# A change to a kernel

A Trainium2 kernel in raw Bass. Each change is traced through the code before it is run; then its result is given, and at the end why.

## The inputs

The reference program's inputs, by name, type and shape:

~~~text
L0_attn_a_x: float32 [8, 256, 256]
L0_attn_a_q_a_w: float32 [192, 256]
L0_attn_a_q_b_w: float32 [2048, 192]
L0_attn_a_kv_a_w: float32 [128, 256]
L0_attn_a_kv_b_w: float32 [3072, 64]
L0_attn_a_o_w: float32 [256, 2048]
L0_attn_b_wq: float32 [256, 16, 128]
L0_attn_b_wk: float32 [256, 16, 128]
L0_attn_b_wv: float32 [256, 16, 128]
L0_attn_b_wo: float32 [16, 128, 256]
L0_ffn_Wg: float32 [8, 256, 256]
L0_ffn_Wu: float32 [8, 256, 256]
L0_ffn_Wd: float32 [8, 256, 256]
L0_ffn_Wr: float32 [256, 8]
L0_ffn_temperature: float32 [1]
~~~

## The kernel

This version passes the check below. Parts that the changes do not touch are left out, as marked.

~~~python
from contextlib import ExitStack
import concourse.bass as bass
from concourse import mybir
import numpy as np
ALU = mybir.AluOpType
ACT = mybir.ActivationFunctionType
AX = mybir.AxisListType.X
F32 = mybir.dt.float32
F32R = mybir.dt.float32r
P = 128
B, T, D = 8, 256, 256
N = B * T
NT = N // P
KD = D // P
G = 512
NG = N // G
TG = G // P
BG = G // T
H = 16
HP = H // 2
QR, KVR, ROT, NOPE, VD = 192, 64, 64, 64, 128
E, F = 8, 256
# ... lines 23 to 26 left out
A_PASS, A_K, A_ROT, A_V, A_O = 0, 256, 320, 576, 704
# ... lines 28 to 35 left out
    sem = lambda n: ctx.enter_context(nc.semaphore(f"{name}_{n}"))
# ... lines 37 to 56 left out
        ins = nc.vector.tensor_scalar(v.normed[:, i, :], c.x[:, s * TG + i, :], v.meanvar[:, s % 2, i, 0:1], v.rstd[:, s % 2, i:i + 1], ALU.subtract, ALU.mult)
# ... lines 58 to 74 left out
def matmul3(nc, out, left, right, start, stop):
    (lh, ll), (rh, rl) = left, right
    nc.tensor.matmul(out, ll, rh, start=start, stop=False)
    nc.tensor.matmul(out, lh, rl, start=False, stop=False)
    return nc.tensor.matmul(out, lh, rh, start=False, stop=stop)
def opening(nc, c, name, a, x, const, small, temperature, order, weights, stage, stage_in):
    with ExitStack() as ctx:
        sem = lambda n: ctx.enter_context(nc.semaphore(f"{name}_{n}"))
        sb = lambda n, s, d=F32: ctx.enter_context(nc.sbuf_tensor(f"{name}_{n}", s, d))
# ... lines 84 to 90 left out
        rope_read, swap_done, sin_done, rotated = sem("rope_read"), sem("swap_done"), sem("sin_done"), sem("rotated")
        keys_hi, keys_lo, turned, values_done = sem("keys_hi"), sem("keys_lo"), sem("turned"), sem("values_done")
        fold_ready, fold_hi = sem("fold_ready"), sem("fold_hi")
# ... lines 94 to 100 left out
        def _(sp):
# ... lines 102 to 113 left out
        def _(pe):
# ... lines 115 to 118 left out
            def project(s, parts):
                pe.wait_ge(norm.lo_done, KD * (s + 1))
                if s == 0:
                    pe.wait_ge(small_lo, 1)
                for m, out, read, count, ready in ((0, Q1, q1_lo, s, q1_ready), (1, Q2, q2_lo, s, q2_ready), (2, KEYS(s), swap_done, s - 1, keys_ready))[parts]:
                    after(pe, read, count)
                    col = slice(m * P, (m + 1) * P)
                    for k in range(KD):
                        ins = matmul3(nc, out, (c.sh[:, k, col], c.sl[:, k, col]), (c.xh[:, k, slot(s)], c.xl[:, k, slot(s)]), k == 0, k == KD - 1)
                    ins.then_inc(ready, 1)
# ... lines 129 to 150 left out
        def _(act):
# ... lines 152 to 164 left out
            def keys_values(s):
# ... lines 166 to 168 left out
                nc.scalar.copy(a.values[:, s * TG:(s + 1) * TG, :], TURNED(s).rearrange("p (t d) -> p t d", d=KVR)).then_inc(values_done, 1)
            norm_hi(nc, c, norm, act, 0, norm_banks)
            split_small()
            for s in range(NG):
                if s + 1 < NG:
                    norm_hi(nc, c, norm, act, s + 1, norm_banks)
                queries(s)
                if s >= 1:
# ... lines 177 to 183 stand in the diff
            def stats(s):
                dve.wait_ge(x_in[s], 16)
                norm_stats(nc, c, norm, dve, s)
            def split_small():
                dve.wait_ge(small_hi, 1)
                nc.vector.tensor_tensor(c.sl[:], small_in[:, :, 0:S_WR], c.sh[:].bitcast(F32), ALU.subtract)
                nc.vector.tensor_tensor(c.wr[:, :, E:2 * E], small_in[:, :, S_WR:S_WR + E], c.wr[:, :, 0:E].bitcast(F32), ALU.subtract).then_inc(small_lo, 1)
# ... lines 191 to 212 left out
                queries(s)
            dve.wait_ge(others_in, 32)
# ... lines 215 to 221 stand in the diff
        def _(pool):
            def rotate(s):
# ... lines 224 to 228 left out
                pool.wait_ge(rope_read, s + 1)
                nc.gpsimd.tensor_tensor(a.keys[64:128, slot(s)], a.keys[64:128, slot(s)], swapped[64:128, s % 2, :], ALU.add).then_inc(rotated, 1)
# ... lines 231 to 244 left out
def fold_product(nc, bank, stage, h):
    r = slice(64 * h, 64 * h + 64)
    for m in range(2):
        ins = nc.tensor.matmul(bank[:, m * KVR:(m + 1) * KVR], stage[r, A_PASS + m * P:A_PASS + (m + 1) * P], stage[r, A_K:A_K + KVR], start=True, stop=True)
    return ins
def fold_parts(bank, stage, w, h):
    rot = stage[:, A_ROT:A_ROT + 4 * ROT].rearrange("p (m h d) -> p m h d", m=2, h=2)
    return ((w[:, :, h, 0:KVR], bank[:, 0:2 * KVR].rearrange("p (m d) -> p m d", m=2)), (w[:, :, h, KVR:P], rot[:, :, h]))
def fold_upper(nc, bank, stage, wh, h):
    for upper, source in fold_parts(bank, stage, wh, h):
        ins = nc.scalar.copy(upper, source)
    return ins
def fold_lower(nc, bank, stage, wh, wl, h):
    for (upper, source), (lower, _) in zip(fold_parts(bank, stage, wh, h), fold_parts(bank, stage, wl, h)):
        ins = nc.vector.tensor_tensor(lower, source, upper.bitcast(F32), ALU.subtract)
    return ins
def fetch(sp, ahead):
    for buffer, source, signal in ahead:
# ... lines 263 to 276 left out
def after(engine, semaphore, count):
    if not isinstance(count, int) or count > 0:
        engine.wait_ge(semaphore, count)
PAIRS = 4
def moved(it, s, j, by):
    at = PAIRS * s + j + by
    return it + at // (PAIRS * NG), at // PAIRS % NG, at % PAIRS
def attention_a(nc, c, name, a, weights, stage, stage_in, norm, ahead):
    with ExitStack() as ctx:
# ... lines 286 to 292 stand in the diff
        negmax, total, inv = sb("negmax", [P, PAIRS, 2]), sb("total", [P, 2, TG, 2]), sb("inv", [P, TG, 2])
        probs = sb("probs", [P, PAIRS, 2, T])
# ... lines 295 to 304 stand in the diff
        S = lambda j: c.ps[:, j % 2, :]
        TURN = lambda u: c.ps[:, 2 + 4 * (u % 2), :]
# ... lines 307 to 313 stand in the diff
        turn_no = lambda it, s, j: (it * NG + s) * (PAIRS + 1) + j
        batch_head = lambda j: (j // 2, j % 2)
        norm_banks = [PROJ(0), PROJ(1)]
        block = ctx.enter_context(nc.Block())
# ... lines 318 to 355 stand in the diff
                if b == 0:
                    pe.wait_ge(q_lo, 2 * slot_no(it, s) + h + 1)
                after(pe, exp_done, g - 1)
# ... lines 359 to 362 left out
                ins.then_inc(scores_ready, 1)
# ... lines 364 to 380 left out
            def mix(it, s):
                n = slot_no(it, s)
                pe.wait_ge(taken, turn_no(it, s, PAIRS - 1) + 1)
                after(pe, mixed_done, n)
                for b in range(2):
                    for k in range(2):
# ... lines 387 to 393 stand in the diff
                    if s == 0:
                        pe.wait_ge(wo_lo, it + 1)
                if bank is OUT:
                    after(pe, out_added, 2 * n + i)
                else:
# ... lines 399 to 407 stand in the diff
                    scores(*moved(it, s, j, 2))
                turn(it, s, j)
# ... lines 410 to 457 stand in the diff
                if not (isinstance(n, int) and n == 0):
                    act.wait_ge(turned, turn_no(it, s, j) - PAIRS)
                after(act, inv_done, n - 1)
                for q in range(2):
                    ins = nc.scalar.activation(probs[:, j, q, :], S(j)[:, q * T:(q + 1) * T], ACT.Exp, bias=negmax[:, j, q:q + 1], accum_out=total[:, s % 2, 2 * b + q, h:h + 1])
                ins.then_inc(exp_done, 1)
            def take_turned(it, s, j):
                act.wait_ge(turned, turn_no(it, s, j) + 1)
                after(act, pv_done, slot_no(it, s))
                nc.scalar.copy(probsT[:, j].rearrange("p k t -> p (k t)"), TURN(s + j)).then_inc(taken, 1)
            def take_inverse(it, s):
                act.wait_ge(turned, turn_no(it, s, PAIRS) + 1)
                after(act, mixed_done, slot_no(it, s))
                nc.scalar.copy(spread[:], TURN(s + PAIRS)).then_inc(taken, 1)
            def mixed_hi(it, s):
                n = slot_no(it, s)
# ... lines 474 to 517 stand in the diff
                after(dve, q_lo, m - 1)
                after(dve, rotated, m - 1)
                times_table(nc.vector, c, raw[:, h, :], PROJ(h), ALL_ROWS, C_COSA)
            def rope_sines(it, s, h):
                times_table(nc.vector, c, swapped[64:96, h, :], PROJ(h)[96:128], slice(96, 128), C_SINA)
                times_table(nc.vector, c, swapped[96:128, h, :], PROJ(h)[64:96], slice(64, 96), C_SINA).then_inc(rope_read, 1)
            def row_max(it, s, j):
                dve.wait_ge(scores_ready, pair_no(it, s, j) + 1)
                nc.vector.tensor_reduce(negmax[:, j, :], S(j).rearrange("p (q t) -> p q t", q=2), AX, ALU.max, negate=True).then_inc(maxed, 1)
            def invert(it, s):
                n = slot_no(it, s)
                dve.wait_ge(exp_done, PAIRS * (n + 1))
                after(dve, wide_done, n)
                nc.vector.reciprocal(inv[:], total[:, s % 2]).then_inc(inv_done, 1)
            def normalise(it, s):
# ... lines 533 to 535 left out
                after(dve, mix_lo, n)
                nc.vector.tensor_tensor(mixed[:], MIX, spread[:], ALU.mult).then_inc(mixed_done, 1)
            def add_out(it, s, i, bank=OUT):
# ... lines 539 to 554 stand in the diff
                    nxt = moved(it, s, 0, 2 * PAIRS)[:2]
                    if j == 0:
                        rope(*nxt, 0)
                        rope_sines(*nxt, 0)
                    if j == 1:
# ... lines 560 to 571 stand in the diff
                    norm_rows(nc, c, norm, dve, s - 2)
                if last and s == 3 and j == 1:
                    norm_lo(nc, c, norm, dve, 0, norm_banks)
# ... lines 575 to 594 stand in the diff
            norm_lo(nc, c, norm, dve, 1, norm_banks)
            norm_rows(nc, c, norm, dve, NG - 2)
            add_out(HP - 1, NG - 1, 0, S(0))
# ... lines 598 to 601 left out
        def _(pool):
            def finish_queries(n, h):
# ... lines 604 to 610 left out
                nc.gpsimd.tensor_tensor(ql[:, n % 2, h, :], raw[:, h, :], qh[:, n % 2, h, :].bitcast(F32), ALU.subtract).then_inc(q_lo, 1)
                pool.wait_ge(q_lo, 2 * n + h + 1)
            def widen(n):
                pool.wait_ge(inv_done, n + 1)
                after(pool, turned, (PAIRS + 1) * n)
                nc.gpsimd.tensor_copy(wide[:], inv[:].unsqueeze(3).to_broadcast([P, TG, 2, KVR])).then_inc(wide_done, 1)
                pool.wait_ge(wide_done, n + 1)
            def mixed_lo(n):
# ... lines 619 to 624 stand in the diff
            for n in range(HP * NG):
# ... lines 626 to 631 left out
                    finish_queries(n + 2, 1)
# ... lines 633 to 638 stand in the diff
def attention_b(nc, c, name, w_qkv, w_out, stage, wo_stage, stage_in, wo_in, own_norm, norm, ahead):
    W = T + P
    with ExitStack() as ctx:
        sem = lambda n: ctx.enter_context(nc.semaphore(f"{name}_{n}"))
        sb = lambda n, s, d=F32: ctx.enter_context(nc.sbuf_tensor(f"{name}_{n}", s, d))
        wh, wl = sb("wh", [P, 3, KD, 2 * P], F32R), sb("wl", [P, 3, KD, 2 * P], F32R)
        woh, wol = sb("woh", [P, 2, D], F32R), sb("wol", [P, 2, D], F32R)
# ... lines 646 to 659 stand in the diff
        PROJ = lambda i: c.ps[:, 3 + i % 2, :]
        MIX = lambda h: c.ps[:, 5 + h, :]
        OUT = c.ps[:, 7, :]
        span = [slice(0, P), slice(P, W)]
# ... lines 664 to 666 left out
        slot_no = lambda it, s: it * NG + s
        pair_no = lambda it, s, j: (it * NG + s) * PAIRS + j
# ... lines 669 to 672 left out
        def _(sp):
# ... lines 674 to 680 left out
        def _(pe):
            def project(it, s, i):
                n = slot_no(it, s)
                if i == 0 and s == 0:
                    pe.wait_ge(w_lo, 2 * it + 1)
                if i >= 2:
                    pe.wait_ge(rope_read, 4 * n + i - 1)
                    pe.wait_ge(swap_done, 4 * n + i - 1)
                else:
                    after(pe, values_done, 2 * n + i - 1)
                col = slice((i // 2) * P, (i // 2) * P + P)
                g = slice(s * G, (s + 1) * G)
                for k in range(KD):
                    ins = matmul3(nc, PROJ(i), (wh[:, i % 2, k, col], wl[:, i % 2, k, col]), (c.xh[:, k, g], c.xl[:, k, g]), k == 0, k == KD - 1)
                ins.then_inc(proj_ready, 1)
            def project_values(it, s, i):
# ... lines 697 to 701 left out
                for t in range(2):
                    tok = slice(s * G + (2 * i + t) * P, s * G + (2 * i + t + 1) * P)
# ... lines 704 to 706 left out
            def scores(it, s, j):
                g = pair_no(it, s, j)
                h, b = j // 2, j % 2
                if b == 0:
                    pe.wait_ge(rotated, 4 * slot_no(it, s) + 2 * h + 2)
                after(pe, maxed, g - 1)
                for q in range(2):
                    ins = nc.tensor.matmul(S(j)[:, span[q]], qk[:, s % 2, 2 * h, b * T + q * P:b * T + (q + 1) * P], qk[:, s % 2, 2 * h + 1, b * T:b * T + (q + 1) * P], start=True, stop=True)
# ... lines 715 to 721 stand in the diff
                ins.then_inc(turned, 1)
            def mix(it, s, j):
                n, g = slot_no(it, s), pair_no(it, s, j)
# ... lines 725 to 728 left out
                if b == 0:
                    after(pe, mix_lo, 2 * n + h - 1)
                out = MIX(h)[:, b * T:(b + 1) * T]
# ... lines 732 to 751 stand in the diff
                if not (last and s == NG - 1 and j >= 2):
                    scores(*moved(it, s, j, 2))
                turn(it, s, j)
                if not (first and s == 0 and j == 0):
                    mix(*moved(it, s, j, -1))
                nxt = moved(it, s, 0, PAIRS)[:2]
                if j == 0 and not (last and s == NG - 1):
                    project(*nxt, 2)
# ... lines 760 to 770 stand in the diff
            def head_pair(it):
                for s in range(NG):
                    for j in range(PAIRS):
                        step(it, s, j)
# ... lines 775 to 787 left out
            head_pair(0)
            with pe.Fori(1, HP - 1) as it:
# ... lines 790 to 799 stand in the diff
            def split_hi(it, part):
                act.wait_ge(stage_in, 16 * (it + 1))
                if part == 0:
                    after(act, proj_ready, 4 * NG * it)
                else:
                    after(act, vproj_ready, 2 * NG * it)
# ... lines 806 to 812 stand in the diff
                act.wait_ge(rope_read, m + 1)
                after(act, rotated, m - 1)
                swap_b(nc, PROJ(i), swapped[:, i % 2, :]).then_inc(swap_done, 1)
            def exps(it, s, j):
                g = pair_no(it, s, j)
                act.wait_ge(maxed, g + 1)
# ... lines 819 to 821 left out
            def take_turned(it, s, j):
# ... lines 823 to 825 left out
                nc.scalar.copy(probsT[:, j % 2, :], TURN).then_inc(probsT_done, 1)
            def take_values(it, s, i):
                n = slot_no(it, s)
                act.wait_ge(vproj_ready, 2 * n + i + 1)
                after(act, pv_done, PAIRS * (n - 1))
                nc.scalar.copy(values[:, s % 2, 2 * i:2 * i + 2, :], PROJ(i).rearrange("p (t d) -> p t d", t=2)).then_inc(values_done, 1)
# ... lines 832 to 838 stand in the diff
                take_turned(it, s, j)
                if not (last and s == NG - 1 and j >= 2):
                    exps(*moved(it, s, j, 2))
                if j == 0 and not (first and s == 0):
                    mixed_hi(*moved(it, s, 0, -PAIRS)[:2], 1)
                if j == 0 and not (last and s == NG - 1):
                    swap(*moved(it, s, 0, PAIRS)[:2], 2)
                    swap(*moved(it, s, 0, PAIRS)[:2], 3)
                if j == 2:
                    mixed_hi(it, s, 0)
                if j in (1, 2) and not (last and s == NG - 1):
                    take_values(*moved(it, s, 0, PAIRS)[:2], j - 1)
                if j == 3 and not (last and s >= NG - 2):
                    swap(*moved(it, s, 0, 2 * PAIRS)[:2], 0)
# ... lines 853 to 859 stand in the diff
            def head_pair(it):
                for s in range(NG):
                    for j in range(PAIRS):
                        step(it, s, j)
# ... lines 864 to 885 left out
        def _(dve):
# ... lines 887 to 892 left out
            def rope(it, s, i):
                m = 4 * slot_no(it, s) + i
                dve.wait_ge(proj_ready, m + 1)
                times_table(nc.vector, c, qk[:, s % 2, i, :], PROJ(i), ALL_ROWS, C_COSB).then_inc(rope_read, 1)
            def row_max(it, s, j):
                g = pair_no(it, s, j)
                after(dve, turned, g - PAIRS + 1)
                dve.wait_ge(scores_ready, g + 1)
                for q in range(2):
# ... lines 902 to 933 stand in the diff
                        rope(*moved(it, s, 0, PAIRS)[:2], 3)
# ... lines 935 to 940 left out
                if j == 3:
                    mixed_lo(it, s, 0)
                    if last and s >= 2:
                        norm_rows(nc, c, norm, dve, s - 2)
# ... lines 945 to 958 stand in the diff
                    for j in range(PAIRS):
                        step(it, s, j)
# ... lines 961 to 970 left out
            rope(0, 1, 0)
# ... lines 972 to 987 stand in the diff
        def _(pool):
# ... lines 989 to 1003 left out
def experts(nc, c, name, weights, stage, stage_in, own_norm, ahead=(), norm=None, result=None):
    with ExitStack() as ctx:
        sem = lambda n: ctx.enter_context(nc.semaphore(f"{name}_{n}"))
        sb = lambda n, s, d=F32: ctx.enter_context(nc.sbuf_tensor(f"{name}_{n}", s, d))
# ... lines 1008 to 1015 left out
        wh, wl = sb("wh", [P, 2, 3, KD, F], F32R), sb("wl", [P, 2, 3, KD, F], F32R)
# ... lines 1017 to 1021 left out
        out_ready, out_added, stored = sem("out_ready"), sem("out_added"), sem("stored")
        GATE = lambda m: c.ps[:, 2 * m, :]
        UP = lambda m: c.ps[:, 2 * m + 1, :]
        OUT = lambda i: c.ps[:, 4 + i, :].rearrange("p (t d) -> p t d", d=D)
# ... lines 1026 to 1032 left out
        def _(sp):
# ... lines 1034 to 1046 left out
        if norm:
            @block.gpsimd
            def _(pool):
# ... lines 1050 to 1052 left out
        def _(pe):
# ... lines 1054 to 1162 left out
        def _(dve):
            done = [0]
            def step(ins):
                done[0] += 1
                ins.then_inc(chained, 1)
                dve.wait_ge(chained, done[0])
# ... lines 1169 to 1226 left out
            def add_out(it, e, s):
                n = 8 * it + 4 * e + s
                if s == 0:
                    dve.wait_ge(col_done, 2 * it + e + 1)
                for i in range(2):
                    dve.wait_ge(out_ready, 2 * n + i + 1)
                    for t in range(2):
                        at = s * TG + 2 * i + t
                        ins = nc.vector.scalar_tensor_tensor(out=c.x[:, at, :], in0=OUT(i)[:, t, :], scalar=col[:, e, at:at + 1], in1=c.x[:, at, :], op0=ALU.mult, op1=ALU.add)
                    ins.then_inc(out_added, 1)
# ... lines 1237 to 1276 left out
def hybrid_kernel(nc, x, const, order, small, temperature, wa, wb_qkv, wb_out, wf, out):
    with ExitStack() as ctx:
        sb = lambda n, s, d=F32: ctx.enter_context(nc.sbuf_tensor(n, s, d))
# ... lines 1280 to 1295 left out
        stored = [ctx.enter_context(nc.semaphore(f"stored_{s}")) for s in range(NG)]
# ... lines 1297 to 1300 left out
        c.ps = ctx.enter_context(nc.psum_tensor("ps", [P, 8, 512], F32))
        with ExitStack() as inner:
            sa = lambda n, s, d=F32: inner.enter_context(nc.sbuf_tensor(n, s, d))
# ... lines 1304 to 1310 stand in the diff
        experts(nc, c, "f1", wf, f_stage, f1_in, norm2, ahead=[(b_stage[:], wb_qkv[0], b_in), (bo_stage[:], wb_out[0], bo_in)], norm=norm3)
        attention_b(nc, c, "ab", wb_qkv, wb_out, b_stage, bo_stage, b_in, bo_in, norm3, norm4, [(f_stage[:, e], wf[e], f2_in[e]) for e in range(2)])
        experts(nc, c, "f2", wf, f_stage, f2_in, norm4, result=(out.rearrange("(t p) d -> p t d", p=P), stored))
def constants():
# ... lines 1315 to 1323 left out
    half = 64
    freqs = np.power(np.float32(10000.0), -np.arange(half, dtype=np.float32) / half).astype(np.float32)
    rad = (pos[None, :] * freqs[:, None]).astype(np.float32)
    mult = np.float32((1.0 / 128.0) ** 0.5)
# ... lines 1328 to 1375 left out
~~~

## The check

Each version is built for the chip and then run in the instruction-level simulator with its race detector on. The run must end, and the outputs must be finite and agree with the reference within bounds. A version can fail by a data race, a semaphore race, a deadlock, NaN or inf, wrong values, a read of memory that it has not written, or a refusal by the build. The simulator fills memory that was never written with NaN and refuses most reads of bytes that still belong to an earlier tile.

## Change 1, to the kernel above

~~~diff
--- before.py
+++ after.py
@@ -177,7 +177,7 @@
                     keys_values(s - 1)
             for h, bank in ((0, Q1), (1, Q2)):
                 act.wait_ge(fold_ready, h + 1)
-                fold_upper(nc, bank, stage, a.wh, h).then_inc(fold_hi, 1)
+                fold_upper(nc, bank, stage, a.wh[:, 0], h).then_inc(fold_hi, 1)
             keys_values(NG - 1)
         @block.vector
         def _(dve):
@@ -215,7 +215,7 @@
             nc.vector.reciprocal(c.inv_temperature[:], c.temperature[:])
             for h, bank in ((0, Q1), (1, Q2)):
                 dve.wait_ge(fold_hi, h + 1)
-                fold_lower(nc, bank, stage, a.wh, a.wl, h)
+                fold_lower(nc, bank, stage, a.wh[:, 0], a.wl[:, 0], h)
             dve.wait_ge(keys_hi, NG)
             keys_lo_parts(nc.vector, c, a, slot(NG - 1))
         @block.gpsimd
@@ -286,7 +286,7 @@
         sem = lambda n: ctx.enter_context(nc.semaphore(f"{name}_{n}"))
         sb = lambda n, s, d=F32: ctx.enter_context(nc.sbuf_tensor(f"{name}_{n}", s, d))
         wh, wl = a.wh, a.wl
-        woh, wol = sb("woh", [P, D], F32R), sb("wol", [P, D], F32R)
+        woh, wol = sb("woh", [P, 2, D], F32R), sb("wol", [P, 2, D], F32R)
         raw = sb("raw", [P, 2, G])
         qh, ql = sb("qh", [P, 2, 2, G], F32R), sb("ql", [P, 2, 2, G], F32R)
         swapped = sb("swapped", [P, 2, G])
@@ -295,10 +295,9 @@
         probsT = sb("probsT", [P, PAIRS, 2, T])
         wide, spread, mixed = sb("wide", [P, TG, 2, KVR]), sb("spread", [P, G]), sb("mixed", [P, G])
         mh, ml = sb("mh", [P, 2, G], F32R), sb("ml", [P, 2, G], F32R)
-        fold_ready, fold_hi, fold_lo = sem("fold_ready"), sem("fold_hi"), sem("fold_lo")
+        fold_ready, fold_hi, fold_lo, fold_rest = sem("fold_ready"), sem("fold_hi"), sem("fold_lo"), sem("fold_rest")
         wo_ready, wo_hi, wo_lo = sem("wo_ready"), sem("wo_hi"), sem("wo_lo")
         proj_ready, rope_read, rotated, q_hi, q_lo = sem("proj_ready"), sem("rope_read"), sem("rotated"), sem("q_hi"), sem("q_lo")
-        outputs_in = sem("outputs_in")
         scores_ready, maxed, exp_done, inv_done, wide_done, mixed_done = sem("scores_ready"), sem("maxed"), sem("exp_done"), sem("inv_done"), sem("wide_done"), sem("mixed_done")
         turned, taken, pv_done, mix_hi, mix_lo = sem("turned"), sem("taken"), sem("pv_done"), sem("mix_hi"), sem("mix_lo")
         out_ready, out_added = sem("out_ready"), sem("out_added")
@@ -307,7 +306,6 @@
         PROJ = lambda h: c.ps[:, 3 + h, :]
         MIX = c.ps[:, 5, :]
         OUT = c.ps[:, 7, :]
-        folded_out = OUT[:, 0:D]
         LAST = (HP - 1, NG - 1, PAIRS - 1)
         slot_no = lambda it, s: it * NG + s
         pair_no = lambda it, s, j: (it * NG + s) * PAIRS + j
@@ -318,38 +316,38 @@
         @block.sync
         def _(sp):
             fetch(sp, ahead)
-            sp.dma_start(stage[:, 0:A_V], weights[1][:, 0:A_V]).then_inc(stage_in, 16)
-            sp.wait_ge(wo_ready, 1)
-            sp.dma_start(stage[:, A_V:], weights[1][:, A_V:]).then_inc(outputs_in, 16)
-            with sp.Fori(2, HP) as it:
-                sp.wait_ge(fold_lo, 2 * it - 2)
-                sp.dma_start(stage[:, 0:A_V], weights[bass.ds(it, 1)].squeeze(0)[:, 0:A_V]).then_inc(stage_in, 16)
+            for it in range(1, HP):
                 sp.wait_ge(wo_ready, it)
-                sp.dma_start(stage[:, A_V:], weights[bass.ds(it, 1)].squeeze(0)[:, A_V:]).then_inc(outputs_in, 16)
+                after(sp, fold_rest, it - 1)
+                sp.dma_start(stage[:], weights[it]).then_inc(stage_in, 16)
         @block.tensor
         def _(pe):
-            def fold_query(it, h):
-                if h == 0:
-                    pe.wait_ge(stage_in, 16 * (it + 1))
-                after(pe, rope_read, 2 * NG * it + h - 1)
-                fold_product(nc, PROJ(h), stage, h).then_inc(fold_ready, 1)
-            def fold_output(it):
-                after(pe, out_added, 2 * NG * it)
-                after(pe, outputs_in, 16 * it)
+            def fold_query(it):
+                pe.wait_ge(stage_in, 16 * (it + 1))
+                pe.wait_ge(rope_read, 2 * slot_no(it - 1, 2) + 1)
                 for h in range(2):
-                    ins = nc.tensor.matmul(folded_out[64 * h:64 * h + 64], stage[:, A_V + h * KVR:A_V + (h + 1) * KVR], stage[:, A_O + h * D:A_O + (h + 1) * D], start=True, stop=True)
+                    ins = fold_product(nc, PROJ(0)[:, h * P:(h + 1) * P], stage, h)
+                ins.then_inc(fold_ready, 1)
+            def fold_output(it, bank):
+                for h in range(2):
+                    ins = nc.tensor.matmul(bank[64 * h:64 * h + 64, 0:D], stage[:, A_V + h * KVR:A_V + (h + 1) * KVR], stage[:, A_O + h * D:A_O + (h + 1) * D], start=True, stop=True)
                 ins.then_inc(wo_ready, 1)
-            def project(it, s, h):
+            def project(it, s, h, half):
                 if s == 0:
-                    after(pe, fold_lo, 2 * it + h - 1)
+                    after(pe, fold_lo, it)
+                    after(pe, fold_rest, it)
+                    if h == 0:
+                        after(pe, wo_lo, it + 1)
+                if s == NG - 1 and h == 0 and not (isinstance(it, int) and it == HP - 1):
+                    pe.wait_ge(fold_lo, it + 1)
                 after(pe, rope_read, 2 * slot_no(it, s) + h - 1)
                 g = slice(s * G, (s + 1) * G)
                 out = PROJ(h)
-                nc.tensor.matmul(out, wl[:, 0, h, :], a.q1h[:, g], start=True, stop=False)
-                nc.tensor.matmul(out, wh[:, 0, h, :], a.q1l[:, g], start=False, stop=False)
-                nc.tensor.matmul(out, wl[:, 1, h, :], a.q2[:, g], start=False, stop=False)
-                nc.tensor.matmul(out, wh[:, 1, h, :], a.q2[:, g], start=False, stop=False)
-                nc.tensor.matmul(out, wh[:, 0, h, :], a.q1h[:, g], start=False, stop=True).then_inc(proj_ready, 1)
+                nc.tensor.matmul(out, wl[:, half, 0, h, :], a.q1h[:, g], start=True, stop=False)
+                nc.tensor.matmul(out, wh[:, half, 0, h, :], a.q1l[:, g], start=False, stop=False)
+                nc.tensor.matmul(out, wl[:, half, 1, h, :], a.q2[:, g], start=False, stop=False)
+                nc.tensor.matmul(out, wh[:, half, 1, h, :], a.q2[:, g], start=False, stop=False)
+                nc.tensor.matmul(out, wh[:, half, 0, h, :], a.q1h[:, g], start=False, stop=True).then_inc(proj_ready, 1)
             def scores(it, s, j):
                 g = pair_no(it, s, j)
                 b, h = batch_head(j)
@@ -387,7 +385,7 @@
                         for h in range(2):
                             ins = nc.tensor.matmul(MIX[64 * h:64 * h + 64, b * T:(b + 1) * T], a.values[:, s * TG + b * 2 + k, :], probsT[:, 2 * b + h, k, :], start=(k == 0), stop=(k == 1))
                 ins.then_inc(pv_done, 1)
-            def output(it, s, i, bank=OUT):
+            def output(it, s, i, half, bank=OUT):
                 n = slot_no(it, s)
                 if i == 0:
                     pe.wait_ge(mix_lo, n + 1)
@@ -399,9 +397,9 @@
                     pe.wait_ge(exp_done, PAIRS * NG * HP)
                 for t in range(2):
                     tok = slice((2 * i + t) * P, (2 * i + t + 1) * P)
-                    ins = matmul3(nc, bank[:, t * D:(t + 1) * D], (mh[:, s % 2, tok], ml[:, s % 2, tok]), (woh[:], wol[:]), True, True)
+                    ins = matmul3(nc, bank[:, t * D:(t + 1) * D], (mh[:, s % 2, tok], ml[:, s % 2, tok]), (woh[:, half, :], wol[:, half, :]), True, True)
                 ins.then_inc(out_ready, 1)
-            def step(it, s, j):
+            def step(it, half, s, j):
                 first, last = it == 0 if isinstance(it, int) else False, it == HP - 1 if isinstance(it, int) else False
                 ahead = not (last and s == NG - 1 and j >= 2)
                 if ahead and j < PAIRS - 1:
@@ -410,48 +408,53 @@
                 if ahead and j == PAIRS - 1:
                     scores(*moved(it, s, j, 2))
                 if j in (0, 1) and not (last and s >= NG - 2):
-                    project(*moved(it, s, 0, 2 * PAIRS)[:2], j)
+                    project(*moved(it, s, 0, 2 * PAIRS)[:2], j, half if s < NG - 2 else 1 - half)
                 if j == 0 and not (first and s <= 1):
-                    output(*moved(it, s, 0, -2 * PAIRS)[:2], 1)
-                if j == 2 and not (first and s == 0):
-                    output(*moved(it, s, 0, -PAIRS)[:2], 0)
-                if s == 1 and j >= 2 and not last:
-                    fold_query(it + 1, j - 2)
-                if s == 1 and j == 1:
-                    fold_output(it)
+                    output(*moved(it, s, 0, -2 * PAIRS)[:2], 1, half if s >= 2 else 1 - half)
+                if j == 3 and not (first and s == 0):
+                    output(*moved(it, s, 0, -PAIRS)[:2], 0, half if s >= 1 else 1 - half)
+                if s == 0 and j == 2 and not last:
+                    fold_query(it + 1)
+                if s == 1 and j == 2 and not last:
+                    pe.wait_ge(rope_read, 2 * slot_no(it, NG - 1) + 1)
+                    fold_output(it + 1, PROJ(0))
                 if j == PAIRS - 1:
                     mix(it, s)
                     turn_inverse(it, s)
                 if last and s == 3 and j == 0:
                     pe.wait_ge(rope_read, 2 * NG * HP)
                     norm_turn(nc, c, norm, pe, 0, norm_banks)
-            def head_pair(it):
+            def head_pair(it, half):
                 for s in range(NG):
                     for j in range(PAIRS):
-                        step(it, s, j)
-            project(0, 0, 0)
-            project(0, 0, 1)
-            project(0, 1, 0)
-            project(0, 1, 1)
+                        step(it, half, s, j)
+            pe.wait_ge(stage_in, 16)
+            fold_output(0, OUT)
+            for s in range(2):
+                for h in range(2):
+                    project(0, s, h, 0)
             scores(0, 0, 0)
             scores(0, 0, 1)
-            head_pair(0)
-            with pe.Fori(1, HP - 1) as it:
-                head_pair(it)
-            head_pair(HP - 1)
-            output(HP - 1, NG - 2, 1)
+            head_pair(0, 0)
+            with pe.Fori(0, HP // 2 - 1) as two:
+                head_pair(2 * two + 1, 1)
+                head_pair(2 * two + 2, 0)
+            head_pair(HP - 1, 1)
+            output(HP - 1, NG - 2, 1, 1)
             norm_turn(nc, c, norm, pe, 1, norm_banks)
-            output(HP - 1, NG - 1, 0, S(0))
-            output(HP - 1, NG - 1, 1, S(1))
+            output(HP - 1, NG - 1, 0, 1, S(0))
+            output(HP - 1, NG - 1, 1, 1, S(1))
             norm_turn(nc, c, norm, pe, 2, norm_banks)
         @block.scalar
         def _(act):
-            def fold_query(it, h):
-                act.wait_ge(fold_ready, 2 * it + h - 1)
-                fold_upper(nc, PROJ(h), stage, wh, h).then_inc(fold_hi, 1)
-            def fold_output(it):
+            def fold_query(it, half):
+                act.wait_ge(fold_ready, it)
+                for h in range(2):
+                    ins = fold_upper(nc, PROJ(0)[:, h * P:(h + 1) * P], stage, wh[:, half], h)
+                ins.then_inc(fold_hi, 1)
+            def fold_output(it, half, bank):
                 act.wait_ge(wo_ready, it + 1)
-                nc.scalar.copy(woh[:], folded_out).then_inc(wo_hi, 1)
+                nc.scalar.copy(woh[:, half, :], bank[:, 0:D]).then_inc(wo_hi, 1)
             def exps(it, s, j):
                 n, (b, h) = slot_no(it, s), batch_head(j)
                 act.wait_ge(maxed, pair_no(it, s, j) + 1)
@@ -474,44 +477,47 @@
                 act.wait_ge(mixed_done, n + 1)
                 after(act, out_ready, 2 * (n - 1))
                 nc.scalar.copy(mh[:, s % 2, :], mixed[:]).then_inc(mix_hi, 1)
-            def step(it, s, j):
+            def step(it, half, s, j):
                 first, last = it == 0 if isinstance(it, int) else False, it == HP - 1 if isinstance(it, int) else False
                 take_turned(it, s, j)
+                if s == 0 and j == 3 and not last:
+                    fold_query(it + 1, 1 - half)
+                if s == 1 and j == 3 and not last:
+                    fold_output(it + 1, 1 - half, PROJ(0))
                 if not (last and s == NG - 1 and j >= 2):
                     exps(*moved(it, s, j, 2))
                 if j == 0 and not (first and s == 0):
                     mixed_hi(*moved(it, s, 0, -PAIRS)[:2])
                 if j == PAIRS - 1:
                     take_inverse(it, s)
-                if s == 1 and j == 3 and not last:
-                    fold_query(it + 1, 0)
-                if s == 2 and j == 0 and not last:
-                    fold_query(it + 1, 1)
                 if last and s == 3 and j == 0:
                     norm_hi(nc, c, norm, act, 0, norm_banks)
-                if j == 1 and s == 1:
-                    fold_output(it)
-            def head_pair(it):
+            def head_pair(it, half):
                 for s in range(NG):
                     for j in range(PAIRS):
-                        step(it, s, j)
+                        step(it, half, s, j)
+            fold_output(0, 0, OUT)
             exps(0, 0, 0)
             exps(0, 0, 1)
-            head_pair(0)
-            with act.Fori(1, HP - 1) as it:
-                head_pair(it)
-            head_pair(HP - 1)
+            head_pair(0, 0)
+            with act.Fori(0, HP // 2 - 1) as two:
+                head_pair(2 * two + 1, 1)
+                head_pair(2 * two + 2, 0)
+            head_pair(HP - 1, 1)
             mixed_hi(HP - 1, NG - 1)
             for s in range(1, NG - 1):
                 norm_hi(nc, c, norm, act, s, norm_banks)
         @block.vector
         def _(dve):
-            def fold_query(it, h):
-                dve.wait_ge(fold_hi, 2 * it + h - 1)
-                fold_lower(nc, PROJ(h), stage, wh, wl, h).then_inc(fold_lo, 1)
-            def fold_output(it):
+            def fold_query(it, half):
+                dve.wait_ge(fold_hi, it)
+                for h in range(2):
+                    (upper, source), _ = fold_parts(PROJ(0)[:, h * P:(h + 1) * P], stage, wh[:, half], h)
+                    ins = nc.vector.tensor_tensor(wl[:, half, :, h, 0:KVR], source, upper.bitcast(F32), ALU.subtract)
+                ins.then_inc(fold_lo, 1)
+            def fold_output(it, half, bank):
                 dve.wait_ge(wo_hi, it + 1)
-                nc.vector.tensor_tensor(wol[:], folded_out, woh[:].bitcast(F32), ALU.subtract).then_inc(wo_lo, 1)
+                nc.vector.tensor_tensor(wol[:, half, :], bank[:, 0:D], woh[:, half, :].bitcast(F32), ALU.subtract).then_inc(wo_lo, 1)
             def rope(it, s, h):
                 m = 2 * slot_no(it, s) + h
                 dve.wait_ge(proj_ready, m + 1)
@@ -539,16 +545,16 @@
                 dve.wait_ge(out_ready, 2 * slot_no(it, s) + i + 1)
                 t = s * TG + 2 * i
                 nc.vector.tensor_tensor(c.x[:, t:t + 2, :], bank.rearrange("p (t d) -> p t d", d=D), c.x[:, t:t + 2, :], ALU.add).then_inc(out_added, 1)
-            def step(it, s, j):
+            def step(it, half, s, j):
                 first, last = it == 0 if isinstance(it, int) else False, it == HP - 1 if isinstance(it, int) else False
                 if not (last and s == NG - 1 and j >= 2):
                     row_max(*moved(it, s, j, 2))
+                if j == 0 and not (first and s <= 1):
+                    add_out(*moved(it, s, 0, -2 * PAIRS)[:2], 0)
                 if j == 0 and not (first and s == 0):
                     normalise(*moved(it, s, 0, -PAIRS)[:2])
                 if j == 1 and not (first and s <= 1):
                     add_out(*moved(it, s, 0, -2 * PAIRS)[:2], 1)
-                if j == 3 and not (first and s == 0):
-                    add_out(*moved(it, s, 0, -PAIRS)[:2], 0)
                 if j == 2:
                     invert(it, s)
                 if not (last and s >= NG - 2):
@@ -560,12 +566,10 @@
                         rope(*nxt, 1)
                     if j == 2:
                         rope_sines(*nxt, 1)
+                if s == 0 and j == 3 and not last:
+                    fold_query(it + 1, 1 - half)
                 if s == 1 and j == 3 and not last:
-                    fold_query(it + 1, 0)
-                if s == 2 and j == 0 and not last:
-                    fold_query(it + 1, 1)
-                if s == 1 and j == 1:
-                    fold_output(it)
+                    fold_output(it + 1, 1 - half, PROJ(0))
                 if last and s >= 2 and j == 2:
                     normalise_stats(s - 2)
                 if last and s >= 2 and j == 3:
@@ -575,20 +579,23 @@
             def normalise_stats(s):
                 dve.wait_ge(out_added, 2 * slot_no(HP - 1, s) + 2)
                 norm_stats(nc, c, norm, dve, s)
-            def head_pair(it):
+            def head_pair(it, half):
                 for s in range(NG):
                     for j in range(PAIRS):
-                        step(it, s, j)
+                        step(it, half, s, j)
+            fold_output(0, 0, OUT)
             for s in range(2):
                 for h in range(2):
                     rope(0, s, h)
                     rope_sines(0, s, h)
             row_max(0, 0, 0)
             row_max(0, 0, 1)
-            head_pair(0)
-            with dve.Fori(1, HP - 1) as it:
-                head_pair(it)
-            head_pair(HP - 1)
+            head_pair(0, 0)
+            with dve.Fori(0, HP // 2 - 1) as two:
+                head_pair(2 * two + 1, 1)
+                head_pair(2 * two + 2, 0)
+            head_pair(HP - 1, 1)
+            add_out(HP - 1, NG - 2, 0)
             normalise(HP - 1, NG - 1)
             add_out(HP - 1, NG - 2, 1)
             normalise_stats(NG - 2)
@@ -619,6 +626,11 @@
                 pool.wait_ge(mix_hi, n + 1)
                 nc.gpsimd.tensor_tensor(ml[:, n % 2, :], mixed[:], mh[:, n % 2, :].bitcast(F32), ALU.subtract).then_inc(mix_lo, 1)
                 pool.wait_ge(mix_lo, n + 1)
+            def fold_rest_parts(it):
+                pool.wait_ge(fold_hi, it)
+                rot = stage[:, A_ROT:A_ROT + 4 * ROT].rearrange("p (m h d) -> p m h d", m=2, h=2)
+                nc.gpsimd.tensor_tensor(wl[:, it % 2, :, :, KVR:P], rot, wh[:, it % 2, :, :, KVR:P].bitcast(F32), ALU.subtract).then_inc(fold_rest, 1)
+                pool.wait_ge(fold_rest, it)
             for n in range(2):
                 for h in range(2):
                     finish_queries(n, h)
@@ -633,6 +645,8 @@
                 else:
                     norm_rstd(nc, c, norm, pool, n + 2 - HP * NG)
                     pool.wait_ge(norm.rstd_done, n + 3 - HP * NG)
+                if n % NG == 0 and n < (HP - 1) * NG:
+                    fold_rest_parts(n // NG + 1)
             mixed_lo(HP * NG - 1)
             for s in range(2, NG):
                 norm_rstd(nc, c, norm, pool, s)
@@ -646,14 +660,15 @@
         qk = sb("qk", [P, 2, 4, G])
         swapped = sb("swapped", [P, 2, G])
         values = sb("values", [P, 2, TG, 2 * P])
-        negmax, total, inv = (sb(n, [P, PAIRS, 2]) for n in ("negmax", "total", "inv"))
+        negmax, total = (sb(n, [P, PAIRS, 2]) for n in ("negmax", "total"))
+        inv = sb("inv", [P, NG, PAIRS, 2])
         probs, probsT = sb("probs", [P, PAIRS, W]), sb("probsT", [P, 2, W])
         mh, ml = sb("mh", [P, 2, 2, G], F32R), sb("ml", [P, 2, 2, G], F32R)
         w_hi, w_lo, wo_hi, wo_lo = sem("w_hi"), sem("w_lo"), sem("wo_hi"), sem("wo_lo")
         proj_ready, rope_read, rotated, values_done = sem("proj_ready"), sem("rope_read"), sem("rotated"), sem("values_done")
-        scores_ready, maxed, exp_done, inv_done, scaled = sem("scores_ready"), sem("maxed"), sem("exp_done"), sem("inv_done"), sem("scaled")
+        scores_ready, maxed, exp_done, inv_done = sem("scores_ready"), sem("maxed"), sem("exp_done"), sem("inv_done")
         turned, probsT_done, pv_done, mix_hi, mix_lo = sem("turned"), sem("probsT_done"), sem("pv_done"), sem("mix_hi"), sem("mix_lo")
-        vproj_ready, out_ready, out_added = sem("vproj_ready"), sem("out_ready"), sem("out_added")
+        vproj_ready, out_ready, half_added, out_added = sem("vproj_ready"), sem("out_ready"), sem("half_added"), sem("out_added")
         swap_done, sin_done = sem("swap_done"), sem("sin_done")
         S = lambda j: c.ps[:, j % 2, :]
         TURN = c.ps[:, 2, 0:W]
@@ -715,7 +730,7 @@
                 ins.then_inc(scores_ready, 1)
             def turn(it, s, j):
                 g = pair_no(it, s, j)
-                pe.wait_ge(scaled, g + 1)
+                pe.wait_ge(exp_done, g + 1)
                 after(pe, probsT_done, g)
                 for i in range(3):
                     ins = nc.tensor.transpose(TURN[:, i * P:(i + 1) * P], probs[:, j, i * P:(i + 1) * P], c.ident)
@@ -732,20 +747,18 @@
                 v = lambda k: values[:, s % 2, 2 * b + k, h * P:(h + 1) * P]
                 nc.tensor.matmul(out, v(0), probsT[:, j % 2, 0:T], start=True, stop=False)
                 nc.tensor.matmul(out[:, P:T], v(1), probsT[:, j % 2, T:W], start=False, stop=True).then_inc(pv_done, 1)
-            def output(it, s, i, bank=OUT):
+            def output(it, s, t, bank=OUT, before=1):
                 n = slot_no(it, s)
-                if i == 0:
+                if t == 0:
                     pe.wait_ge(mix_lo, 2 * n + 2)
                     if s == 0:
                         pe.wait_ge(wo_lo, it + 1)
-                if bank is OUT:
-                    after(pe, out_added, 2 * n + i)
-                else:
+                if bank is not OUT:
                     pe.wait_ge(exp_done, PAIRS * NG * HP)
-                for t in range(2):
-                    tok = slice((2 * i + t) * P, (2 * i + t + 1) * P)
-                    for h in range(2):
-                        ins = matmul3(nc, bank[:, t * D:(t + 1) * D], (mh[:, s % 2, h, tok], ml[:, s % 2, h, tok]), (woh[:, h, :], wol[:, h, :]), h == 0, h == 1)
+                after(pe, out_added, TG * n + t + 1 - before)
+                tok = slice(t * P, (t + 1) * P)
+                for h in range(2):
+                    ins = matmul3(nc, bank[:, h * D:(h + 1) * D], (mh[:, s % 2, h, tok], ml[:, s % 2, h, tok]), (woh[:, h, :], wol[:, h, :]), True, True)
                 ins.then_inc(out_ready, 1)
             def step(it, s, j):
                 first, last = it == 0 if isinstance(it, int) else False, it == HP - 1 if isinstance(it, int) else False
@@ -760,11 +773,15 @@
                     project(*nxt, 3)
                 if j in (1, 2) and not (last and s == NG - 1):
                     project_values(*nxt, j - 1)
-                if j >= 2 and not (first and s == 0) and not (last and s == NG - 1 and j == 3):
+                if j >= 2 and not (first and s == 0):
                     output(*moved(it, s, 0, -PAIRS)[:2], j - 2)
+                if j == 0 and not (first and s <= 1):
+                    output(*moved(it, s, 0, -2 * PAIRS)[:2], 3)
                 if j == 3 and not (last and s >= NG - 2):
                     project(*moved(it, s, 0, 2 * PAIRS)[:2], 0)
                     project(*moved(it, s, 0, 2 * PAIRS)[:2], 1)
+                if j == 3 and not (first and s == 0):
+                    output(*moved(it, s, 0, -PAIRS)[:2], 2)
                 if last and s == 3 and j == 0:
                     pe.wait_ge(values_done, 2 * NG * HP)
                     norm_turn(nc, c, norm, pe, 0, norm_banks)
@@ -790,10 +807,12 @@
                 head_pair(it)
             head_pair(HP - 1)
             mix(*LAST)
-            output(HP - 1, NG - 2, 1)
+            output(HP - 1, NG - 2, 3, S(0), 3)
             norm_turn(nc, c, norm, pe, 1, norm_banks)
-            output(HP - 1, NG - 1, 0, S(0))
-            output(HP - 1, NG - 1, 1, S(1))
+            output(HP - 1, NG - 1, 0, S(1), 3)
+            output(HP - 1, NG - 1, 1, OUT, 3)
+            output(HP - 1, NG - 1, 2, S(0), 3)
+            output(HP - 1, NG - 1, 3, S(1), 3)
             norm_turn(nc, c, norm, pe, 2, norm_banks)
         @block.scalar
         def _(act):
@@ -806,7 +825,7 @@
                 nc.scalar.copy(flat(wh[:, parts[part]]), flat(stage[:, parts[part]])).then_inc(w_hi, 1)
             def split_wo(it):
                 act.wait_ge(wo_in, 16 * (it + 1))
-                after(act, out_ready, 2 * NG * it)
+                after(act, out_ready, TG * NG * it)
                 nc.scalar.copy(woh[:], wo_stage[:]).then_inc(wo_hi, 1)
             def swap(it, s, i):
                 m = 4 * slot_no(it, s) + i
@@ -832,7 +851,7 @@
             def mixed_hi(it, s, h):
                 n = slot_no(it, s)
                 act.wait_ge(pv_done, PAIRS * n + 2 * h + 2)
-                after(act, out_ready, 2 * (n - 1))
+                after(act, out_ready, TG * (n - 1))
                 nc.scalar.copy(mh[:, s % 2, h, :], MIX(h)).then_inc(mix_hi, 1)
             def step(it, s, j):
                 first, last = it == 0 if isinstance(it, int) else False, it == HP - 1 if isinstance(it, int) else False
@@ -853,7 +872,7 @@
                     swap(*moved(it, s, 0, 2 * PAIRS)[:2], 1)
                 if s == NG - 2 and not last and j in (1, 3):
                     split_hi(it + 1, j // 2)
-                if s == 0 and j == 3:
+                if s == 1 and j == 0:
                     split_wo(it)
                 if last and s == 3 and j == 0:
                     norm_hi(nc, c, norm, act, 0, norm_banks)
@@ -902,32 +921,31 @@
                     mask = c.const[:, C_MASK + (1 - q) * P:C_MASK + 2 * P]
                     ins = nc.vector.tensor_tensor_reduce(out=probs[:, j, span[q]], in0=S(j)[:, span[q]], in1=mask, scale=-1.0, scalar=3e38, op0=ALU.add, op1=ALU.min, accum_out=negmax[:, j, q:q + 1])
                 ins.then_inc(maxed, 1)
-            def scale(it, s, j):
-                g = pair_no(it, s, j)
-                dve.wait_ge(exp_done, g + 1)
-                nc.vector.reciprocal(inv[:, j, :], total[:, j, :]).then_inc(inv_done, 1)
-                dve.wait_ge(inv_done, g + 1)
-                for q in range(2):
-                    ins = nc.vector.tensor_scalar(probs[:, j, span[q]], probs[:, j, span[q]], inv[:, j, q:q + 1], None, ALU.mult)
-                ins.then_inc(scaled, 1)
+            def invert(it, s, j):
+                dve.wait_ge(exp_done, pair_no(it, s, j) + 1)
+                nc.vector.reciprocal(inv[:, s, j, :], total[:, j, :]).then_inc(inv_done, 1)
             def mixed_lo(it, s, h):
                 n = slot_no(it, s)
                 dve.wait_ge(mix_hi, 2 * n + h + 1)
                 nc.vector.tensor_tensor(ml[:, s % 2, h, :], MIX(h), mh[:, s % 2, h, :].bitcast(F32), ALU.subtract).then_inc(mix_lo, 1)
-            def add_out(it, s, i, bank=OUT):
-                dve.wait_ge(out_ready, 2 * slot_no(it, s) + i + 1)
-                t = s * TG + 2 * i
-                nc.vector.tensor_tensor(c.x[:, t:t + 2, :], bank.rearrange("p (t d) -> p t d", d=D), c.x[:, t:t + 2, :], ALU.add).then_inc(out_added, 1)
+            def add_out(it, s, t, bank=OUT):
+                u, at = TG * slot_no(it, s) + t, s * TG + t
+                dve.wait_ge(out_ready, u + 1)
+                dve.wait_ge(inv_done, PAIRS * (slot_no(it, s) + 1))
+                for h, done in ((0, half_added), (1, out_added)):
+                    if h == 1:
+                        dve.wait_ge(half_added, u + 1)
+                    nc.vector.scalar_tensor_tensor(out=c.x[:, at, :], in0=bank[:, h * D:(h + 1) * D], scalar=inv[:, s, 2 * h + t // 2, t % 2:t % 2 + 1], in1=c.x[:, at, :], op0=ALU.mult, op1=ALU.add).then_inc(done, 1)
             def step(it, s, j):
                 first, last = it == 0 if isinstance(it, int) else False, it == HP - 1 if isinstance(it, int) else False
                 if not (last and s == NG - 1 and j == 3):
-                    scale(*moved(it, s, j, 1))
-                if j == 0 and not (first and s <= 1):
-                    add_out(*moved(it, s, 0, -2 * PAIRS)[:2], 1)
-                if j == 3 and not (first and s == 0):
-                    add_out(*moved(it, s, 0, -PAIRS)[:2], 0)
+                    invert(*moved(it, s, j, 1))
                 if not (last and s == NG - 1 and j >= 2):
                     row_max(*moved(it, s, j, 2))
+                if j >= 2 and not (first and s == 0):
+                    add_out(*moved(it, s, 0, -PAIRS)[:2], j - 2)
+                if j <= 1 and not (first and s <= 1):
+                    add_out(*moved(it, s, 0, -2 * PAIRS)[:2], j + 2)
                 if j == 0:
                     if not (last and s == NG - 1):
                         rope(*moved(it, s, 0, PAIRS)[:2], 2)
@@ -945,14 +963,14 @@
                     if not (last and s >= NG - 2):
                         rope(*moved(it, s, 0, 2 * PAIRS)[:2], 0)
                         rope(*moved(it, s, 0, 2 * PAIRS)[:2], 1)
-                if s == 1 and j == 0:
+                if s == 1 and j == 1:
                     split_wo(it)
-                if last and (s, j) in ((2, 1), (3, 1)):
+                if last and (s, j) in ((2, 2), (3, 2)):
                     normalise_stats(s - 2)
                 if last and s == 3 and j == 1:
                     norm_lo(nc, c, norm, dve, 0, norm_banks)
             def normalise_stats(s):
-                dve.wait_ge(out_added, 2 * slot_no(HP - 1, s) + 2)
+                dve.wait_ge(out_added, TG * slot_no(HP - 1, s) + TG)
                 norm_stats(nc, c, norm, dve, s)
             def head_pair(it):
                 for s in range(NG):
@@ -972,16 +990,19 @@
             rope(0, 1, 1)
             row_max(0, 0, 0)
             row_max(0, 0, 1)
-            scale(0, 0, 0)
+            invert(0, 0, 0)
             for it in range(HP):
                 head_pair(it)
             mixed_lo(HP - 1, NG - 1, 1)
-            add_out(HP - 1, NG - 2, 1)
+            add_out(HP - 1, NG - 2, 2)
+            add_out(HP - 1, NG - 2, 3, S(0))
             normalise_stats(NG - 2)
             norm_lo(nc, c, norm, dve, 1, norm_banks)
             norm_rows(nc, c, norm, dve, NG - 2)
-            add_out(HP - 1, NG - 1, 0, S(0))
-            add_out(HP - 1, NG - 1, 1, S(1))
+            add_out(HP - 1, NG - 1, 0, S(1))
+            add_out(HP - 1, NG - 1, 1, OUT)
+            add_out(HP - 1, NG - 1, 2, S(0))
+            add_out(HP - 1, NG - 1, 3, S(1))
             normalise_stats(NG - 1)
             norm_lo(nc, c, norm, dve, NG - 2, norm_banks)
         @block.gpsimd
@@ -1304,7 +1325,7 @@
             a = Core()
             a.q1h, a.q1l, a.q2 = sa("q1h", [P, N], F32R), sa("q1l", [P, N], F32R), sa("q2", [P, N], F32R)
             a.keys, a.kh, a.kl = sa("keys", [P, N]), sa("kh", [P, N], F32R), sa("kl", [P, N], F32R)
-            a.wh, a.wl = sa("a_wh", [P, 2, 2, P], F32R), sa("a_wl", [P, 2, 2, P], F32R)
+            a.wh, a.wl = sa("a_wh", [P, 2, 2, 2, P], F32R), sa("a_wl", [P, 2, 2, 2, P], F32R)
             a.values = sa("values", [P, NT, KVR])
             opening(nc, c, "open", a, x, const, small, temperature, order, wa, a_stage, a_in)
             attention_a(nc, c, "aa", a, wa, a_stage, a_in, norm2, [(f_stage[:, e], wf[e], f1_in[e]) for e in range(2)])
~~~

### Trace

1. The diff, hunk by hunk.
 - Opening: folds go to `a.wh[:, 0]`, `a.wl[:, 0]`.
 - attention_a allocation: `woh`, `wol` gain a half axis; `fold_rest` is added; `outputs_in` and `folded_out` go.
 - SP: one whole-stage DMA per head pair.
 - PE: both heads' `fold_query` products go into `PROJ(0)`; `fold_output` goes to `PROJ(0)`, or to OUT for pair 0; `project` and `output` take `half`.
 - ACT and DVE: matching folds, with `add_out(.., 0)` moved to j == 0.
 - Pool: `fold_rest_parts`.
 - attention_b: `scale` becomes `invert`, `inv` becomes [P, NG, PAIRS, 2], and output and add run per token tile with `half_added` and tail banks S(0), S(1), OUT.
 - Core: `a_wh`, `a_wl` double.

2. Halves. `head_pair(0, 0)`, then two = 0, 1, 2 gives pairs (1,2), (3,4), (5,6) with halves 1, 0, then `head_pair(7, 1)`. Half is the pair's parity. `project` at step s = 0, 1 targets the same pair (`half`), and at s = 2, 3 the next (`1 - half`). `output(.., 1)` looks back two slots and `output(.., 0)` one; their tests `s >= 2` and `s >= 1` match. Pool uses `it % 2` with `n // NG + 1`, the same parity.

3. Stage reuse. For it = 2, SP waits `wo_ready >= 2` and `fold_rest >= 1`. Who still reads weights[1]? PE's query and output products precede `wo_ready`. ACT's rotary copy precedes `fold_hi`, which Pool awaits before its own rotary read and `fold_rest`. DVE takes only `(upper, source), _`, the PSUM part. For it = 1 the opening block has finished, and `fold_output(0, OUT)` raises `wo_ready` to 1. The stage is safe.

4. PROJ(0) against other engines. At pair 0, s = 0, j = 2, PE waits `rope_read >= 5`: slot 2, head 0, including its sines. The fold is read by ACT, then by DVE after `fold_hi >= 1`. The next writer, `project(0, 3, 0)`, waits `fold_lo >= 1`. At s = 1, j = 2 PE waits `rope_read >= 7` before `fold_output(1, PROJ(0))`; `project(1, 0, 0)` waits `fold_lo >= 1`, `fold_rest >= 1` and `wo_lo >= 2`. In the middle, pair 3 uses 2*14+1 = 29 and fold counts of 4. Pair 7 folds nothing. Cross-engine access is closed.

5. PROJ(0) against PE itself. The new loop is `ins = fold_product(nc, PROJ(0)[:, h * P:(h + 1) * P], stage, h)`. Inside, `r = slice(64 * h, 64 * h + 64)`, so head 0 contracts over partitions 0-63 and head 1 over 64-127. These are different row tiles of the PE array. Each writes all 128 output partitions: columns 0-127 and 128-255 of bank 3. Before, the targets were `PROJ(0)` and `PROJ(1)`, separate banks, as Q1 and Q2 still are in the opening.

6. Is queue order enough here? The Trainium skill's PSUM page says that different row tiles may not access one PSUM bank at the same time, that software must synchronise them, and that such writes into one bank × quadrant raise the collision error, disjoint columns being no help. The tensor engine page has matmuls on distinct row groups start about 4 ns apart and run concurrently. Between head 0's second matmul and head 1's first there is no wait; the only increment is `ins.then_inc(fold_ready, 1)` after both heads. All four quadrants are shared. Nothing orders these writes apart. The suspicion stands at the first `fold_query(1)`.

7. Do the cleared bits matter too? Every fold matmul has `start=True, stop=True` and nothing accumulates, so clearing the bank's bits loses nothing. `fold_output` writes output partitions 64*h with K = 128: column tiles, which may share a bank. `fold_product`'s two m values share one row tile.

8. Weight buffers. ACT overwrites `wh[:, 1-half]` after `fold_ready`, behind the previous pair's last `project` on PE. `woh[:, 1-half]` is rewritten after `wo_ready` at s = 1, j = 2; its last reader, `output(it-1, 3, 1)`, is at s = 1, j = 0. Both close by matmul completion order.

9. Deadlock in attention_a? Pool at n = 4*it waits `fold_hi >= it + 1`, from ACT at s = 0, j = 3. ACT needs PE's fold at j = 2 and `turn(it, 0, 3)`, which precedes `output` in step j = 3. `fold_rest(it+1)` is needed by PE only at s = 2, j = 0. The stage load needs the previous pair's `fold_rest`. No cycle. Moving `add_out(.., 0)` to j = 0 matches PE's `output(.., 1)` later in its own j = 0.

10. attention_b inverse. Pair j is head j // 2, batch j % 2, so `inv[:, s, 2 * h + t // 2, t % 2]` selects head, batch and query tile correctly. `add_out` waits for all four `inv_done` of the slot. The slot's `inv` is next written a head pair later. `turn` now waits `exp_done`, whose producer is the last writer of `probs`. Scaling each head's output product is algebraically the same.

11. attention_b output. Inside the loop u = 4n + t waits `out_added >= u`, so OUT is free. In `add_out` the second head waits `half_added >= u + 1` before reading `c.x` again. In the tail n = 31: t = 1 in OUT waits `out_added >= 123`, so index 122, OUT's previous user, is added. t = 2 in S(0) waits 124, covering index 123, and t = 3 in S(1) waits 125, covering index 124. `split_wo` at s = 1, j = 0 waits `TG * NG * it`, reached by the output in that same PE step, whose own wait needs only DVE's j = 0. These close.

12. Operands and space. Pool's `fold_rest` subtraction touches only SBUF, in a partition plus three dims. `scalar_tensor_tensor` has one PSUM tensor input, with its scalar and second tensor in SBUF. attention_a grows by 4 KiB for the folded weights and 2 KiB for `woh` and `wol`; several allocations are in omitted lines, so no total can be formed.

13. Weighing. Half indexing, stage reuse, bank handovers between engines and attention_b's counts all close. The one open fault is the pair of unordered row-tile writes into bank 3, first met in head pair 0. A PSUM bank conflict is the expected failure. The remaining doubt is whether the detector tells row tiles apart within one engine; if it does not, the arithmetic would pass.

Verdict before the run: it fails with a data race (chance of passing: 46 in 100).

### Result

The version failed with a data race.

~~~text
PsumBankConflict: PSUM bank conflict (core 0): PE WRITE(ps) and the earlier PE WRITE(ps) both use PSUM bank 3, partitions 0-31, and nothing orders them: the earlier instruction is PE instruction #200 and engine PE is only synchronized with PE instructions through #173. PSUM collision: two Tensor Engine matmuls from different row tiles (stationary operands at SBUF partitions 0 and 64, tiling mode 64x128) write the same PSUM bank quadrant (partitions 0-127 and 0-127) without ordering. The PE array runs different row tiles of one tiling mode concurrently; on trn2 this is NRT error 1004 (PSUM_COLLISION) at 4 or more fp32 columns per matmul and silently wrong sums at 1-2 columns.
Prior Instruction I-601 :  PE Matmult out=[dt.float32@ps_set+1600:[[4096, 128], [1, 64]]] in=[dt.float32@a_stage_set+256:[[1216, 64], [1, 64]], dt.float32@a_stage_set+128:[[1216, 64], [1, 128]]] start_tensor_calc=True stop_tensor_calc=True tile_size=(64, 128) tile_position=(0, 0) 
Current Instruction I-602 :  PE Matmult out=[dt.float32@ps_set+1664:[[4096, 128], [1, 64]]] in=[dt.float32@a_stage_set+78080:[[1216, 64], [1, 64]], dt.float32@a_stage_set+77824:[[1216, 64], [1, 128]]] start_tensor_calc=True stop_tensor_calc=True tile_size=(64, 128) tile_position=(64, 0) 
~~~

## Trying a fix

Step 6 found this: I-601 ends head 0 and I-602 starts head 1, rows 0 and 64, both in bank 3. A repair can make PE await head 0's completion before head 1, keeping both products in `PROJ(0)`. ACT's `fold_ready` count must then double.

~~~diff
--- before.py
+++ after.py
@@ -327,6 +327,7 @@
                 pe.wait_ge(rope_read, 2 * slot_no(it - 1, 2) + 1)
                 for h in range(2):
-                    ins = fold_product(nc, PROJ(0)[:, h * P:(h + 1) * P], stage, h)
-                ins.then_inc(fold_ready, 1)
+                    fold_product(nc, PROJ(0)[:, h * P:(h + 1) * P], stage, h).then_inc(fold_ready, 1)
+                    if h == 0:
+                        pe.wait_ge(fold_ready, 2 * it - 1)
             def fold_output(it, bank):
                 for h in range(2):
@@ -449,5 +450,5 @@
         def _(act):
             def fold_query(it, half):
-                act.wait_ge(fold_ready, it)
+                act.wait_ge(fold_ready, 2 * it)
                 for h in range(2):
                     ins = fold_upper(nc, PROJ(0)[:, h * P:(h + 1) * P], stage, wh[:, half], h)
~~~

At `it` = 1 PE waits for 1 after head 0 and ACT for 2; at `it` = 7 the counts are 13 and 14. PE waits only on its own earlier matmul, so no cycle arises, and no memory is added. The run stopped in head pair 0, so attention_b's new per-tile counts are unproven. They close on paper, but the place of `mixed_lo(.., 1)` rests on left-out lines and leaves some doubt. Chance of passing: 83 in 100.

The patched version passed the check.

The run confirms that ordering head 0's product before head 1's removes the conflict, and the new attention_b counts held too; the patched version was not run on a chip. It cures the fault: each row tile's writes complete before the other's start, and both products stay in `PROJ(0)`. What it adds is one PE wait in each `fold_query`. The forecast's doubt over `mixed_lo(.., 1)` concerned left-out lines.

## Why change 1 failed

The rule is in the message and in the Trainium skill's PSUM page: different row tiles may not write one bank and quadrant at once, and disjoint columns do not help. Before the change, `fold_product(nc, PROJ(h), stage, h)` put the heads in banks 3 and 4. A chip would be harmed too: at 4 or more columns the PSUM page reports error 1004. This kernel on a chip was not run.

The trace in hindsight. The verdict was right and reached by the real cause. Step 6 decided it, with the row tiles and the shared bank set out in step 5. The result settles the doubt in step 13: the detector does tell row tiles apart within one engine. The patched version passes with only the fold ordering and its count changed, which agrees in the simulator with the closures in steps 2 to 4 and 8 to 11. Step 12 left the space total open because allocations are left out; the patched version adds no memory, and the build accepted it.

To carry over. When a change packs matmul outputs into one PSUM bank, check the start partitions and contraction range of their operands: writes by different row tiles of one tiling mode into the same bank and quadrant must be ordered by completion, for instance by a semaphore wait, even on disjoint columns.
